# A change to a kernel

A Trainium2 kernel in raw Bass. Each change is traced through the code before it is run; then its result is given, and at the end why.

## The inputs

From the reference program:

~~~python
kernel_name = 'mk_adj_ffn_d1_adj_r2_c6b4ce'
_drawn_inputs = setup_inputs
def setup_inputs(seed: int=0):
    np.random.seed(seed)
    _w = jnp.asarray
    def _rec_inputs():
        import jax
        import jax.numpy as jnp
        _gk = jax.random.key(seed)
        x = -0.0002928 + 1 * jax.random.normal(jax.random.fold_in(_gk, 1), (32, 256, 128), jnp.float32)
        _a = jax.random.bernoulli(jax.random.fold_in(_gk, 2), 0.03125, (32, 256, 256))
        _a = jnp.logical_or(_a, jnp.swapaxes(_a, -1, -2))
        _a = jnp.logical_or(_a, jnp.eye(256, dtype=bool))
        _af = _a.astype(jnp.float32)
        adj = _af
        return (x, adj)
    x, adj = _rec_inputs()
    def _L0_gnn_setup():
        import jax, jax.numpy as jnp
        import numpy as np
        B, N, D_IN, D_OUT = (16, 512, 128, 128)
        NEG_INF = -9000000000000000.0
        LRELU_SLOPE = 0.2
        key = jax.random.key(seed)
        k1, k2, k3, k4 = jax.random.split(key, 4)
        x = jax.random.normal(k1, (B, N, D_IN), dtype=jnp.float32)
        adj_matrix = jax.random.randint(k2, (B, N, N), 0, 2).astype(jnp.float32)
        w_lim = float(np.sqrt(6.0 / (D_IN + D_OUT)))
        a_lim = float(np.sqrt(6.0 / (2 * D_OUT + 1)))
        W = jax.random.uniform(k3, (D_IN, D_OUT), minval=-w_lim, maxval=w_lim, dtype=jnp.float32)
        a = jax.random.uniform(k4, (2 * D_OUT, 1), minval=-a_lim, maxval=a_lim, dtype=jnp.float32)
        return {'x': x, 'adj_matrix': adj_matrix, 'W': W, 'a': a}
    _L0_gnn_all = _L0_gnn_setup()
    _L0_gnn_in = {k: v for k, v in _L0_gnn_all.items() if k in ('W', 'a')}
    del _L0_gnn_all
    def _L0_ffn_setup():
        import jax, jax.numpy as jnp
        import numpy as np
        TOP_K = 2
        key = jax.random.key(seed)
        ks = jax.random.split(key, 4)
        B, L, D, H, E = (8, 2048, 128, 512, 8)
        s = 0.02
        return {'x': jax.random.normal(ks[0], (B, L, D), jnp.float32), 'Wg': jax.random.normal(ks[1], (D, E), jnp.float32) * s, 'bg': jnp.zeros((E,), jnp.float32), 'W1': jax.random.normal(ks[2], (E, D, H), jnp.float32) * s, 'b1': jnp.zeros((E, H), jnp.float32), 'W2': jax.random.normal(ks[3], (E, H, D), jnp.float32) * s, 'b2': jnp.zeros((E, D), jnp.float32)}
    _L0_ffn_all = _L0_ffn_setup()
    _L0_ffn_in = {k: v for k, v in _L0_ffn_all.items() if k in ('Wg', 'bg', 'W1', 'b1', 'W2', 'b2')}
    del _L0_ffn_all
    return {'x': x, 'adj': adj, 'L0_gnn_W': _L0_gnn_in['W'], 'L0_gnn_a': _L0_gnn_in['a'], 'L0_ffn_Wg': _L0_ffn_in['Wg'], 'L0_ffn_bg': _L0_ffn_in['bg'], 'L0_ffn_W1': _L0_ffn_in['W1'], 'L0_ffn_b1': _L0_ffn_in['b1'], 'L0_ffn_W2': _L0_ffn_in['W2'], 'L0_ffn_b2': _L0_ffn_in['b2']}
def setup_inputs(seed=0):
    import zlib
    import numpy as np
    out = dict(_drawn_inputs(seed))
    spreads = {'L0_ffn_bg': (0.0, 0.1), 'L0_ffn_b1': (0.0, 0.494), 'L0_ffn_b2': (0.0, 0.1)}
    factors = {}
    for name, (base, spread) in spreads.items():
        noise = np.random.default_rng([zlib.crc32(name.encode()), seed]).standard_normal(out[name].shape)
        drawn = base * np.exp(spread * noise) if base else spread * noise
        out[name] = jnp.asarray(drawn.astype(out[name].dtype))
    for name, factor in factors.items():
        out[name] = (out[name] * factor).astype(out[name].dtype)
    return out
~~~

## The kernel

This version passes the check below. Parts that the changes do not touch are left out, as marked.

~~~python
from contextlib import ExitStack
import concourse.bass as bass
from concourse import mybir
F32 = mybir.dt.float32
F32R = mybir.dt.float32r
BF16 = mybir.dt.bfloat16
I32 = mybir.dt.int32
U32 = mybir.dt.uint32
ALU = mybir.AluOpType
ACT = mybir.ActivationFunctionType
AX = mybir.AxisListType
P = 128
G, N, D = 32, 256, 128
T = N // P
E, H, K = 8, 512, 2
C = H // P
TOK = G * N
TILES = TOK // P
ROW = D + 2
STRIDE = TOK + P
SLOTS = TOK * K // P + E
# ... lines 22 to 26 left out
EPS = 1e-5
RING = 8
CH = 8
# ... lines 30 to 39 stand in the diff
    w1_hi w2_hi w1_lo w2_lo
    cnt_ready over_ready ntile_ready ntri_ready cumend_ready comp_ready eid_ready span_ready
    spanmul_ready rowsum_ready tab_f tab_ready pads_done dummy_done
    xt_ps xt_hi xt_lo up_ps biased gelu_done gt_ps gt_hi gt_lo down_ps y_half y_full y_scaled
    first_add second_add stored passed_pool passed_dve
""".split()
def build(nc, x, adj, W, a, Wg, bg, W1, b1, W2, b2, out):
    xs = nc.dram_tensor("routed_rows", (XS_ROWS, ROW), F32, kind="Internal").ap()
    ytok = nc.dram_tensor("expert_out", (K * TOK, D), F32, kind="Internal").ap()
    x_tiles = x.rearrange("g (t p) d -> p (g t) d", p=P)
    out_tiles = out.rearrange("g (t p) d -> p (g t) d", p=P)
    adj_tiles = adj.rearrange("g (t p) j -> g p t j", p=P)
    y_tiles = ytok.rearrange("(k n p) d -> k p n d", k=K, p=P)
    with ExitStack() as ctx:
# ... lines 54 to 60 stand in the diff
        y_in = [ctx.enter_context(nc.semaphore(f"y_in{i}")) for i in range(4)]
        bank = [ctx.enter_context(nc.psum_tensor(f"bank{i}", [P, 512], F32)) for i in range(8)]
        X = sb("X", [P, TILES + 4, D])
# ... lines 64 to 66 left out
        iota_e = sb("iota_e", [P, E])
# ... lines 68 to 73 left out
        bg_rep = sb("bg_rep", [P, E])
# ... lines 75 to 77 left out
        W1hi = sb("W1hi", [P, E * H], F32R)
        W1lo = sb("W1lo", [P, E * H], F32R)
        W2hl = sb("W2hl", [P, E * C, 2, D], F32R)
# ... lines 81 to 89 stand in the diff
        dst_sb = sb("dst_sb", [P, 2, N])
        relu_sb = sb("relu_sb", [P, 2, T, N])
        mask = sb("mask", [P, 2, T, N])
        e_sb = sb("e_sb", [P, 2, T, N])
        emax = sb("emax", [P, 2, T])
        nmax = sb("nmax", [P, 2, T])
        p_sb = sb("p_sb", [P, 2, T, N])
# ... lines 97 to 105 stand in the diff
        top = sb("top", [P, 2, T, 8])
        topi = sb("topi", [P, 2, T, 8], U32)
        pick = sb("pick", [P, 2, T, K])
        gap = sb("gap", [P, 2, 4, T])
        hot = sb("hot", [P, 2, T, K, E])
        sel = sb("sel", [P, 2, T, E], BF16)
        pos = sb("pos", [P, 2, T, E])
        posm = sb("posm", [P, 2, T, K, E])
        slot = sb("slot", [P, 2, T, K], I32)
        base = sb("base", [P, E])
        base0 = sb("base0", [P, E])
        dest = sb("dest", [P, T, K])
        eps_t = sb("eps_t", [P, 1])
# ... lines 119 to 143 left out
        xt = part(RING, ROW)
        xTh = sb("xTh", [P, 2, P], F32R)
# ... lines 146 to 148 left out
        gTh = sb("gTh", [P, 2, H], F32R)
        gTl = sb("gTl", [P, 2, H], F32R)
        ya = part(2, D)
        yb = part(2, D)
        ys = part(RING, D)
# ... lines 154 to 156 left out
        def ready(eng, name, g):
            eng.wait_ge(s[name], g + 1)
        def freed(eng, name, g, depth=2):
            if not isinstance(g, int) or g >= depth:
                eng.wait_ge(s[name], g + 1 - depth)
        def alone(eng):
            eng.sem_inc(s["passed_pool" if eng is nc.gpsimd else "passed_dve"], 1)
        def steps_of(eng, start, count, unroll, lag, step):
            for i in range(start):
                step(i, i % unroll)
            with eng.Fori(start, count - unroll + 1, unroll) as i0:
                for j in range(unroll):
                    step(i0 + j, j)
            for i in range(count, count + lag):
# ... lines 171 to 186 stand in the diff
            sp.dma_start(Wg_sb[:], Wg).then_inc(s["weights_in"], 16)
            sp.dma_start(bg_rep[:], bg.rearrange("(o e) -> o e", o=1).to_broadcast([P, E])).then_inc(s["weights_in"], 16)
            load_graph(1, 1)
            sp.dma_start(W1s.rearrange("p (e h) -> p e h", e=E), W1.rearrange("e d h -> d e h")).then_inc(s["ffn_weights_in"], 16)
            sp.dma_start(W2s, W2.rearrange("e (c p) d -> p (e c) d", p=P)).then_inc(s["ffn_weights_in"], 16)
# ... lines 192 to 233 left out
        def _(pool):
# ... lines 235 to 257 left out
            pool.iota(row0[:], pattern=[[P, SLOTS]], base=0, channel_multiplier=0,
                      allow_small_or_imprecise_dtypes=True)
# ... lines 260 to 271 stand in the diff
                alone(pool)
                pool.indirect_dma_start(ytok, bass.IndirectOffsetOnAxis(ap=xt[:, b, D + 1:D + 2].bitcast(I32), axis=0),
                                        ys[:, b, :], None, bounds_check=SKIP - 1, oob_is_err=False
                                        ).then_inc(tile_out[b], 16)
            steps_of(pool, RING, SLOTS, RING, 0, send_tile)
        @block.tensor
        def _(pe):
# ... lines 279 to 284 left out
            def transpose_xhat(g, b):
                ready(pe, "xhat_ready", g)
                freed(pe, "xhat_t_sb", g, 1)
                for t in range(T):
                    m = nc.tensor.transpose(bank[0][:, t * P:(t + 1) * P], xhat[:, b, t, :], ident[:])
                m.then_inc(s["xhat_t_ps"], 1)
            def project(g, b):
# ... lines 292 to 298 left out
                nc.tensor.matmul(bank[2][:, 0:N], wa2[:], xhatT[:, b, :], start=True, stop=True).then_inc(s["dst_ps"], 1)
            def transpose_p(g, b):
                ready(pe, "p_ready", g)
                freed(pe, "p_t_sb", g, 1)
                for j in range(T):
                    for t in range(T):
                        m = nc.tensor.transpose(bank[3][:, j * N + t * P:j * N + (t + 1) * P],
                                                p_sb[:, b, t, j * P:(j + 1) * P], ident[:])
                m.then_inc(s["p_t_ps"], 1)
            def attend(g, b):
                ready(pe, "p_t_sb", g)
                freed(pe, "x1_ready", g, 1)
                for t in range(T):
                    for j in range(T):
                        m = nc.tensor.matmul(bank[4][:, t * D:(t + 1) * D], pT[:, b, j, t * P:(t + 1) * P],
                                             h_sb[:, b, j, 0:D], start=(j == 0), stop=(j == T - 1))
                m.then_inc(s["attn_ps"], 1)
            def transpose_xn(g, b):
                ready(pe, "rows_ready", g)
                freed(pe, "xn_t_sb", g, 1)
                for t in range(T):
                    m = nc.tensor.transpose(bank[5][:, t * P:(t + 1) * P], rows[:, b, t, 0, 0:D], ident[:])
                m.then_inc(s["xn_t_ps"], 1)
            def gate(g, b):
                ready(pe, "xn_t_sb", g)
                freed(pe, "logits_sb", g, 1)
                for t in range(T):
                    m = nc.tensor.matmul(bank[6][:, t * E:(t + 1) * E], xnT[:, b, t * P:(t + 1) * P], Wg_sb[:],
                                         start=True, stop=True)
                m.then_inc(s["logits_ps"], 1)
            def count(g, b):
# ... lines 330 to 335 left out
                nc.tensor.matmul(c[:, 2 * E:3 * E], ones[:], sel[:, b, 0, :], start=True, stop=False)
                nc.tensor.matmul(c[:, 2 * E:3 * E], ones[:], sel[:, b, 1, :], start=False, stop=True
# ... lines 338 to 357 stand in the diff
            pe.wait_ge(s["w1_lo"], G)
            pe.wait_ge(s["w2_lo"], G)
            def turn_x(i, b, r):
                pe.wait_ge(tile_in[r], (i - r) * 2 + 16)
                freed(pe, "xt_lo", i)
                nc.tensor.transpose(bank[b][:, 0:P], xt[:, r, 0:D], ident[:]).then_inc(s["xt_ps"], 1)
# ... lines 364 to 371 left out
                nc.tensor.matmul(o[:], xTl[:, b, :], hi, start=False, stop=True).then_inc(s["up_ps"], 1)
# ... lines 373 to 392 left out
            def expert_step(i, j):
# ... lines 394 to 400 left out
                if on(i, 3, SLOTS):
                    down(i - 3, 1 - b)
# ... lines 403 to 415 stand in the diff
                nc.scalar.activation(h_sb[:, b, :, :].rearrange("p t d -> p (t d)"), bank[1][:, 0:T * (D + 2)],
                                     ACT.Copy).then_inc(s["h_sb"], 1)
                ready(act, "dst_ps", g)
                freed(act, "e_sum", g)
                nc.scalar.activation(dst_sb[:, b, :], bank[2][:, 0:N], ACT.Copy, scale=SLOPE).then_inc(s["dst_sb"], 1)
                ready(act, "h_sb", g)
                for t in range(T):
# ... lines 423 to 436 stand in the diff
                nc.scalar.activation(dst, src, ACT.Copy).then_inc(s[done], 1)
            def gate_exp(g, b):
                ready(act, "gap_ready", g)
                nc.scalar.activation(gap[:, b, 1, :], gap[:, b, 0, :], ACT.Exp).then_inc(s["gap_exp"], 1)
            def split_weights(g):
                if isinstance(g, int) and g == 0:
                    act.wait_ge(s["ffn_weights_in"], 64)
                nc.scalar.activation(W1hi[:, bass.ds(g * P, P)], W1s[:, bass.ds(g * P, P)], ACT.Copy
                                     ).then_inc(s["w1_hi"], 1)
                nc.scalar.activation(W2hl[:, bass.ds(g, 1), 0, :].rearrange("p o d -> p (o d)"),
                                     W2s[:, bass.ds(g, 1), :].rearrange("p o d -> p (o d)"), ACT.Copy
# ... lines 448 to 502 stand in the diff
            dve.tensor_copy(base[:], base0[:]).then_inc(s["base_init"], 1)
            dve.wait_ge(s["wa_ps"], 1)
            dve.tensor_scalar(Waug[:, D:D + 2], bank[1][:, 0:2], 1.0 - SLOPE, None, ALU.mult).then_inc(s["wrep_ready"], 1)
            dve.tensor_copy(Waug[:, 0:D], Wsb[:]).then_inc(s["wa_sb"], 1)
# ... lines 507 to 558 stand in the diff
                for t in range(T):
# ... lines 560 to 669 stand in the diff
            dve.tensor_copy(base_i[:], base[0:1, :]).then_inc(s["tab_f"], 1)
            dve.wait_ge(s["cnt_ready"], 1)
            dve.tensor_tensor(over[:], cnt[:].rearrange("o (e x) -> o e x", x=1).to_broadcast([1, E, TILES]),
# ... lines 673 to 695 left out
            dve.tensor_scalar(eid_i[:, 0:SLOTS], eid[:], float(E - 1), None, ALU.min).then_inc(s["tab_f"], 1)
            dve.wait_ge(s["rowsum_ready"], 1)
            dve.tensor_tensor(row_i[:, 0:SLOTS], rowsum[:], row0[:], ALU.add).then_inc(s["tab_f"], 1)
            dve.wait_ge(s["tab_f"], 3)
# ... lines 700 to 705 stand in the diff
                                      ).then_inc(s["xt_lo"], 1)
                if on(i, 1, SLOTS):
                    n, q = i - 1, 1 - b
                    e = dve.value_load(eid_i[0:1, bass.ds(n, 1)], min_val=0, max_val=E - 1)
                    ready(dve, "up_ps", n)
                    freed(dve, "gelu_done", n)
# ... lines 712 to 733 stand in the diff
                dve.wait_ge(y_in[c % 4], 32 * (c // 4 + 1))
                dve.tensor_tensor(xc, xc, ybuf[:, (c % 4) * 2, :], ALU.add).then_inc(s["first_add"], 1)
                dve.wait_ge(s["first_add"], c + 1)
                dve.tensor_tensor(xc, xc, ybuf[:, (c % 4) * 2 + 1, :], ALU.add).then_inc(s["second_add"], 1)
# ... lines 738 to 753 left out
~~~

## The check

Each version is built for the chip and then run in the instruction-level simulator with its race detector on. The run must end, and the outputs must be finite and agree with the reference within bounds. A version can fail by a data race, a semaphore race, a deadlock, NaN or inf, wrong values, a read of memory that it has not written, or a refusal by the build. The simulator fills memory that was never written with NaN and refuses most reads of bytes that still belong to an earlier tile. The race detector takes semaphore waits and drains, with what follows from them, as order. Queue order serves between TensorE's matmuls and transposes, except in the row-tile case below; on another engine it does not order a compute instruction's write after an earlier compute instruction's read, whatever the distance. It also counts as data races, when nothing orders them, two engines on one PSUM bank and 32-partition quadrant, reads included; two matmuls from different row tiles of one tiling mode into one bank and quadrant; and two Pool instructions in which different Q7 cores both read or both write the same 16 partitions, the cores being counted from each operand's start partition. A wait on an engine's compute instruction covers its earlier compute instructions. Most reads of SBUF or PSUM bytes last written under another tensor's name are refused, padding included.

## Change 1, to the kernel above

~~~diff
--- before.py
+++ after.py
@@ -30,10 +30,10 @@
 NCH = TILES // CH
 SEMAPHORES = """
     consts_made ident_zero weights_in ffn_weights_in wt_ps wt_sb wa_ps wa_sb wrep_ready
-    ln1_stats ln1_mv ln1_log ln1_root ln1_n1 ln1_n2 ln1_rstd xhat_ready
-    xhat_t_ps xhat_t_sb h_ps dst_ps h_sb dst_sb relu_sb
+    ln1_stats ln2_stats moments_ready log_ready root_ready newton1 newton2 rstd_ready
+    shift_ready xhat_ready xhat_t_ps xhat_t_sb h_ps dst_ps h_sb dst_sb relu_sb
     mask_ready e_sum e_max negmax_ready p_ready rinv_ready p_t_ps p_t_sb attn_ps
-    x1_ready ln2_stats ln2_mv ln2_log ln2_root ln2_n1 ln2_n2 ln2_rstd rows_ready
+    x1_ready rows_ready
     xn_t_ps xn_t_sb logits_ps logits_sb top_ready index_ready picks_ready gap_ready gap_exp
     gate_den gate_first gates_ready onehot_ready sel_ready count_ps pos_ready posmask_ready
     slots_ready base_ready dest_ready dest_moved base_init dest_init
@@ -54,7 +54,8 @@
         def sb(name, shape, dt=F32):
             return ctx.enter_context(nc.sbuf_tensor(name, shape, dt))
         s = {n: ctx.enter_context(nc.semaphore(n)) for n in SEMAPHORES}
-        graph_in = [ctx.enter_context(nc.semaphore(f"graph_in{i}")) for i in range(2)]
+        x_in = [ctx.enter_context(nc.semaphore(f"x_in{i}")) for i in range(2)]
+        adj_in = [ctx.enter_context(nc.semaphore(f"adj_in{i}")) for i in range(2)]
         rows_sent = [ctx.enter_context(nc.semaphore(f"rows_sent{i}")) for i in range(2)]
         tile_in = [ctx.enter_context(nc.semaphore(f"tile_in{i}")) for i in range(RING)]
         tile_out = [ctx.enter_context(nc.semaphore(f"tile_out{i}")) for i in range(RING)]
@@ -81,9 +82,10 @@
         W1s = Wstage[:, 0, :]
         W2s = Wstage[:, 1, :].rearrange("p (b d) -> p b d", d=D)
         adj_sb = sb("adj_sb", [P, 2, T, N])
-        st1 = sb("st1", [P, 2, T, 6])
-        mv1 = sb("mv1", [P, 2, T, 2])
-        rt1 = sb("rt1", [P, 2, 4, T])
+        stat = sb("stat", [P, 2, 2, T, 6])
+        mean_var = sb("mean_var", [P, 2, 2, T, 2])
+        root = sb("root", [P, 2, 4, 2, T])
+        shift = sb("shift", [P, 2, T])
         xhat = sb("xhat", [P, 2, T, D])
         xhatT = sb("xhatT", [P, 2, N])
         h_sb = sb("h_sb", [P, 2, T, D + 2])
@@ -97,9 +99,6 @@
         psums = sb("psums", [P, 2, T])
         rinv = sb("rinv", [P, 2, T])
         pT = sb("pT", [P, 2, T, N])
-        st2 = sb("st2", [P, 2, T, 6])
-        mv2 = sb("mv2", [P, 2, T, 2])
-        rt2 = sb("rt2", [P, 2, 4, T])
         rows = sb("rows", [P, 2, T, K, ROW])
         xnT = sb("xnT", [P, 2, N])
         lg = sb("lg", [P, 2, T, E])
@@ -171,16 +170,21 @@
                 step(i, i % unroll)
         def on(i, lag, count):
             return not isinstance(i, int) or 0 <= i - lag < count
-        LAST = 4
-        FIRST = 6
+        def norms(u):
+            if not isinstance(u, int):
+                return slice(0, 2)
+            return slice(0 if u < G else 1, 2 if u >= 3 else 1)
+        LAST = 5
+        FIRST = 8
         block = ctx.enter_context(nc.Block())
         @block.sync
         def _(sp):
             def load_graph(g, b):
+                freed(sp, "ln1_stats", g)
+                sp.dma_start(X[:, bass.ds(g * T, T), :], x_tiles[:, bass.ds(g * T, T), :]).then_inc(x_in[b], 16)
                 freed(sp, "mask_ready", g)
                 sp.dma_start(adj_sb[:, b, :, :], adj_tiles[bass.ds(g, 1)].rearrange("o p t j -> (o p) t j")
-                             ).then_inc(graph_in[b], 16)
-                sp.dma_start(X[:, bass.ds(g * T, T), :], x_tiles[:, bass.ds(g * T, T), :]).then_inc(graph_in[b], 16)
+                             ).then_inc(adj_in[b], 16)
             load_graph(0, 0)
             sp.dma_start(Wsb[:], W).then_inc(s["weights_in"], 16)
             sp.dma_start(a_sb[:], a.rearrange("(k o) x -> o (k x)", k=2), allow_slow_non_contiguous=True).then_inc(s["weights_in"], 16)
@@ -260,12 +264,32 @@
             pool.iota(dest[:], pattern=[[P, T], [TOK, K]], base=0, channel_multiplier=1,
                       allow_small_or_imprecise_dtypes=True).then_inc(s["consts_made"], 1)
             def send_rows(g, b):
+                if not isinstance(g, int) or g >= 2:
+                    pool.wait_ge(rows_sent[b], (g - b) * 32)
+                if not isinstance(g, int) or g >= 1:
+                    pool.wait_ge(s["dest_moved"], g)
+                alone(pool)
+                pool.tensor_copy(rows[:, b, :, :, D + 1].bitcast(I32), dest[:]).then_inc(s["dest_ready"], 1)
+                ready(pool, "w1_hi", g)
+                alone(pool)
+                pool.tensor_tensor(W1lo[:, bass.ds(g * P, P)], W1s[:, bass.ds(g * P, P)],
+                                   W1hi[:, bass.ds(g * P, P)].bitcast(F32), ALU.subtract).then_inc(s["w1_lo"], 1)
+                ready(pool, "w2_hi", g)
+                alone(pool)
+                pool.tensor_tensor(W2hl[:, bass.ds(g, 1), 1, :].rearrange("p o d -> p (o d)"),
+                                   W2s[:, bass.ds(g, 1), :].rearrange("p o d -> p (o d)"),
+                                   W2hl[:, bass.ds(g, 1), 0, :].rearrange("p o d -> p (o d)").bitcast(F32),
+                                   ALU.subtract).then_inc(s["w2_lo"], 1)
+                ready(pool, "dest_ready", g)
+                alone(pool)
+                pool.tensor_scalar(dest[:], dest[:], float(N), None, ALU.add).then_inc(s["dest_moved"], 1)
                 ready(pool, "slots_ready", g)
                 alone(pool)
                 for t in range(T):
                     for k in range(K):
                         pool.indirect_dma_start(xs, bass.IndirectOffsetOnAxis(ap=slot[:, b, t, k:k + 1], axis=0),
                                                 rows[:, b, t, k, :], None).then_inc(rows_sent[b], 16)
+            pool.wait_ge(s["consts_made"], 1)
             steps_of(pool, 2, G, 2, 0, send_rows)
             def send_tile(i, b):
                 ready(pool, "y_scaled", i)
@@ -338,20 +362,20 @@
                                  ).then_inc(s["count_ps"], 1)
             def first_layer(i, j):
                 b = j % 2
-                if on(i, 0, G):
-                    transpose_xhat(i, b)
+                if on(i, 3, G):
+                    transpose_p(i - 3, 1 - b)
                 if on(i, 4, G):
-                    count(i - 4, b)
-                if on(i, 2, G):
-                    transpose_p(i - 2, b)
+                    transpose_xn(i - 4, b)
+                if on(i, 1, G):
+                    transpose_xhat(i - 1, 1 - b)
+                if on(i, 5, G):
+                    count(i - 5, 1 - b)
                 if on(i, 3, G):
-                    transpose_xn(i - 3, 1 - b)
-                if on(i, 0, G):
-                    project(i, b)
-                if on(i, 3, G):
-                    gate(i - 3, 1 - b)
-                if on(i, 2, G):
-                    attend(i - 2, b)
+                    attend(i - 3, 1 - b)
+                if on(i, 4, G):
+                    gate(i - 4, b)
+                if on(i, 1, G):
+                    project(i - 1, 1 - b)
             steps_of(pe, FIRST, G, 2, LAST, first_layer)
             pe.wait_ge(s["tab_ready"], 1)
             pe.wait_ge(s["base_ready"], G)
@@ -403,13 +427,26 @@
             steps_of(pe, RING, SLOTS, RING, 3, expert_step)
         @block.scalar
         def _(act):
+            nc.scalar.preload_act_table_set("natural_log_exp_and_others")
             act.wait_ge(s["wt_ps"], 1)
             nc.scalar.activation(WT[:], bank[0][:, 0:P], ACT.Copy).then_inc(s["wt_sb"], 1)
-            def root(g, b, mv, rt, stats, log, done):
-                ready(act, stats, g)
-                nc.scalar.activation(rt[:, b, 0, :], mv[:, b, :, 1], ACT.Ln, bias=eps_t[:, 0:1]).then_inc(s[log], 1)
-                ready(act, log, g)
-                nc.scalar.activation(rt[:, b, 1, :], rt[:, b, 0, :], ACT.Exp, scale=-0.5).then_inc(s[done], 1)
+            def roots(u, b, step):
+                n = norms(u)
+                if step == 0:
+                    ready(act, "moments_ready", u)
+                    nc.scalar.activation(root[:, b, 0, n, :], mean_var[:, b, n, :, 1], ACT.Ln, bias=eps_t[:, 0:1]
+                                         ).then_inc(s["log_ready"], 1)
+                else:
+                    ready(act, "log_ready", u)
+                    nc.scalar.activation(root[:, b, 1, n, :], root[:, b, 0, n, :], ACT.Exp, scale=-0.5
+                                         ).then_inc(s["root_ready"], 1)
+            def norm1(g, b):
+                ready(act, "shift_ready", g)
+                freed(act, "xhat_t_ps", g)
+                for t in range(T):
+                    m = nc.scalar.activation(xhat[:, b, t, :], X[:, bass.ds(g * T + t, 1), :].rearrange("p o d -> p (o d)"),
+                                             ACT.Identity, bias=shift[:, b, t:t + 1], scale=root[:, b, 2, 0, t:t + 1])
+                m.then_inc(s["xhat_ready"], 1)
             def take_scores(g, b):
                 ready(act, "h_ps", g)
                 freed(act, "attn_ps", g)
@@ -423,14 +460,15 @@
                     m = nc.scalar.activation(relu_sb[:, b, t, :], bank[2][:, 0:N], ACT.Relu,
                                              bias=h_sb[:, b, t, D:D + 1], scale=1.0 - SLOPE)
                 m.then_inc(s["relu_sb"], 1)
-            def exps(g, b):
-                ready(act, "negmax_ready", g)
-                freed(act, "p_t_ps", g)
-                freed(act, "rinv_ready", g)
-                for t in range(T):
-                    m = nc.scalar.activation(p_sb[:, b, t, :], e_sb[:, b, t, :], ACT.Exp, bias=nmax[:, b, t:t + 1],
-                                             accum_out=psums[:, b, t:t + 1])
-                m.then_inc(s["p_ready"], 1)
+            def exps(g, b, t):
+                if t == 0:
+                    ready(act, "negmax_ready", g)
+                    freed(act, "p_t_ps", g)
+                    freed(act, "rinv_ready", g)
+                m = nc.scalar.activation(p_sb[:, b, t, :], e_sb[:, b, t, :], ACT.Exp, bias=nmax[:, b, t:t + 1],
+                                         accum_out=psums[:, b, t:t + 1])
+                if t == T - 1:
+                    m.then_inc(s["p_ready"], 1)
             def copy_out(g, b, ps, dst, src, done, user):
                 ready(act, ps, g)
                 freed(act, user, g)
@@ -448,55 +486,55 @@
                                      ).then_inc(s["w2_hi"], 1)
             def first_layer(i, j):
                 b = j % 2
+                if on(i, 1, G + 3):
+                    roots(i - 1, 1 - b, 0)
                 if on(i, 3, G):
-                    root(i - 3, 1 - b, mv2, rt2, "ln2_mv", "ln2_log", "ln2_root")
-                if on(i, 0, G):
-                    root(i, b, mv1, rt1, "ln1_mv", "ln1_log", "ln1_root")
+                    exps(i - 3, 1 - b, 0)
+                if on(i, 1, G + 3):
+                    roots(i - 1, 1 - b, 1)
+                if on(i, 3, G):
+                    exps(i - 3, 1 - b, 1)
                 if on(i, 2, G):
-                    exps(i - 2, b)
+                    take_scores(i - 2, b)
+                if on(i, 3, G):
+                    copy_out(i - 3, 1 - b, "p_t_ps", pT[:, 1 - b, :, :].rearrange("p j n -> p (j n)"), bank[3][:],
+                             "p_t_sb", "attn_ps")
+                if on(i, 5, G):
+                    gate_exp(i - 5, 1 - b)
                 if on(i, 1, G):
-                    take_scores(i - 1, 1 - b)
-                if on(i, 0, G):
-                    copy_out(i, b, "xhat_t_ps", xhatT[:, b, :], bank[0][:, 0:N], "xhat_t_sb", "dst_ps")
+                    norm1(i - 1, 1 - b)
                 if on(i, 4, G):
-                    gate_exp(i - 4, b)
-                if on(i, 2, G):
-                    copy_out(i - 2, b, "p_t_ps", pT[:, b, :, :].rearrange("p j n -> p (j n)"), bank[3][:],
-                             "p_t_sb", "attn_ps")
-                if on(i, 3, G):
-                    copy_out(i - 3, 1 - b, "xn_t_ps", xnT[:, 1 - b, :], bank[5][:, 0:N], "xn_t_sb", "logits_ps")
-                if on(i, 4, G):
-                    split_weights(i - 4)
+                    copy_out(i - 4, b, "xn_t_ps", xnT[:, b, :], bank[5][:, 0:N], "xn_t_sb", "logits_ps")
+                if on(i, 1, G):
+                    copy_out(i - 1, 1 - b, "xhat_t_ps", xhatT[:, 1 - b, :], bank[0][:, 0:N], "xhat_t_sb", "dst_ps")
+                if on(i, 5, G):
+                    split_weights(i - 5)
             steps_of(act, FIRST, G, 2, LAST, first_layer)
             def expert_step(i, j):
                 b = j % 2
-                if on(i, 4, SLOTS):
-                    n, r = i - 4, (j - 4) % RING
+                if on(i, 0, SLOTS):
+                    ready(act, "xt_ps", i)
+                    freed(act, "up_ps", i)
+                    nc.scalar.activation(xTh[:, b, :], bank[b][:, 0:P], ACT.Copy).then_inc(s["xt_hi"], 1)
+                if on(i, 5, SLOTS):
+                    n, r = i - 5, (j - 5) % RING
                     ready(act, "y_full", n)
                     if isinstance(i, int):
                         if n >= RING:
                             act.wait_ge(tile_out[r], n // RING * 16)
-                    elif j >= 4:
-                        act.wait_ge(tile_out[r], (i - j) * 2)
                     else:
-                        before_loop_round(i, j, r)
-                    nc.scalar.activation(ys[:, r, :], yb[:, b, :], ACT.Copy, scale=xt[:, r, D:D + 1]
+                        act.wait_ge(tile_out[r], (i - j) * 2 - (0 if j >= 5 else 16))
+                    nc.scalar.activation(ys[:, r, :], yb[:, 1 - b, :], ACT.Copy, scale=xt[:, r, D:D + 1]
                                          ).then_inc(s["y_scaled"], 1)
-                if on(i, 0, SLOTS):
-                    ready(act, "xt_ps", i)
-                    freed(act, "up_ps", i)
-                    nc.scalar.activation(xTh[:, b, :], bank[b][:, 0:P], ACT.Copy).then_inc(s["xt_hi"], 1)
+                if on(i, 2, SLOTS):
+                    ready(act, "gt_ps", i - 2)
+                    freed(act, "down_ps", i - 2)
+                    nc.scalar.activation(gTh[:, b, :], bank[4 + b][:], ACT.Copy).then_inc(s["gt_hi"], 1)
                 if on(i, 1, SLOTS):
                     ready(act, "biased", i - 1)
                     freed(act, "gt_ps", i - 1)
                     nc.scalar.activation(g_sb[:, 1 - b, :], hb[:, 1 - b, :], ACT.Gelu).then_inc(s["gelu_done"], 1)
-                if on(i, 2, SLOTS):
-                    ready(act, "gt_ps", i - 2)
-                    freed(act, "down_ps", i - 2)
-                    nc.scalar.activation(gTh[:, b, :], bank[4 + b][:], ACT.Copy).then_inc(s["gt_hi"], 1)
-            def before_loop_round(i, j, r):
-                act.wait_ge(tile_out[r], (i - j) * 2 - 16)
-            steps_of(act, 2 * RING, SLOTS, RING, 4, expert_step)
+            steps_of(act, 2 * RING, SLOTS, RING, 5, expert_step)
         @block.vector
         def _(dve):
             dve.wait_ge(s["consts_made"], 1)
@@ -507,52 +545,58 @@
             dve.tensor_copy(wa2[:], bank[1][:, 1:2].to_broadcast([P, P])).then_inc(s["wrep_ready"], 1)
             dve.wait_ge(s["wa_sb"], 1)
             dve.wait_ge(s["base_init"], 1)
-            def stats(g, b, src, st, mv, n_stats, n_mv):
-                for t in range(T):
-                    m = dve.bn_stats(st[:, b, t, :], src(t))
-                m.then_inc(s[n_stats], 1)
-                ready(dve, n_stats, g)
+            def xg(g, t):
+                return X[:, bass.ds(g * T + t, 1), :].rearrange("p o d -> p (o d)")
+            def stats(g, b, norm, done, t):
+                m = dve.bn_stats(stat[:, b, norm, t, :], xg(g, t))
+                if t == T - 1:
+                    m.then_inc(s[done], 1)
+            def moments(i, b):
+                n = norms(i)
+                if n.start == 0:
+                    ready(dve, "ln1_stats", i)
+                if n.stop == 2:
+                    ready(dve, "ln2_stats", i - 3)
                 alone(dve)
-                for t in range(T):
-                    m = dve.bn_aggr(mv[:, b, t, :], st[:, b, t, :])
-                m.then_inc(s[n_mv], 1)
-            def newton(g, b, mv, rt, name):
-                ready(dve, f"{name}_root", g)
-                ready(dve, f"{name}_mv", g)
-                dve.scalar_tensor_tensor(out=rt[:, b, 2, :], in0=mv[:, b, :, 1], scalar=EPS, in1=rt[:, b, 1, :],
-                                         op0=ALU.add, op1=ALU.mult).then_inc(s[f"{name}_n1"], 1)
-                ready(dve, f"{name}_n1", g)
-                dve.scalar_tensor_tensor(out=rt[:, b, 3, :], in0=rt[:, b, 2, :], scalar=-0.5, in1=rt[:, b, 1, :],
-                                         op0=ALU.mult, op1=ALU.mult).then_inc(s[f"{name}_n2"], 1)
-                ready(dve, f"{name}_n2", g)
-                dve.scalar_tensor_tensor(out=rt[:, b, 2, :], in0=rt[:, b, 3, :], scalar=1.5, in1=rt[:, b, 1, :],
-                                         op0=ALU.add, op1=ALU.mult).then_inc(s[f"{name}_rstd"], 1)
-                ready(dve, f"{name}_rstd", g)
-            def norm1(g, b):
-                newton(g, b, mv1, rt1, "ln1")
-                freed(dve, "xhat_t_ps", g)
-                for t in range(T):
-                    m = dve.tensor_scalar(xhat[:, b, t, :], X[:, bass.ds(g * T + t, 1), :].rearrange("p o d -> p (o d)"),
-                                          mv1[:, b, t, 0:1], rt1[:, b, 2, t:t + 1], ALU.subtract, ALU.mult)
-                m.then_inc(s["xhat_ready"], 1)
-            def norm2(g, b, r):
-                newton(g, b, mv2, rt2, "ln2")
-                if not isinstance(g, int) or g >= 2:
-                    dve.wait_ge(rows_sent[b], (g - r) * 32)
-                for t in range(T):
-                    m = dve.tensor_scalar(rows[:, b, t, :, 0:D],
-                                          X[:, bass.ds(g * T + t, 1), :].to_broadcast([P, K, D]),
-                                          mv2[:, b, t, 0:1], rt2[:, b, 2, t:t + 1], ALU.subtract, ALU.mult)
-                m.then_inc(s["rows_ready"], 1)
-            def scores(g, b):
+                for q in range(n.start, n.stop):
+                    for t in range(T):
+                        m = dve.bn_aggr(mean_var[:, b, q, t, :], stat[:, b, q, t, :])
+                m.then_inc(s["moments_ready"], 1)
+            def newton(u, b, step):
+                n = norms(u)
+                src, dst, num, op, done, wait = [
+                    (mean_var[:, b, n, :, 1], 2, EPS, ALU.add, "newton1", "root_ready"),
+                    (root[:, b, 2, n, :], 3, -0.5, ALU.mult, "newton2", "newton1"),
+                    (root[:, b, 3, n, :], 2, 1.5, ALU.add, "rstd_ready", "newton2")][step]
+                ready(dve, wait, u)
+                dve.scalar_tensor_tensor(out=root[:, b, dst, n, :], in0=src, scalar=num, in1=root[:, b, 1, n, :],
+                                         op0=op, op1=ALU.mult).then_inc(s[done], 1)
+            def make_shift(g, b):
+                ready(dve, "rstd_ready", g)
+                dve.scalar_tensor_tensor(out=shift[:, b, :], in0=mean_var[:, b, 0, :, 0], scalar=-1.0,
+                                         in1=root[:, b, 2, 0, :], op0=ALU.mult, op1=ALU.mult
+                                         ).then_inc(s["shift_ready"], 1)
+            def norm2(g, b, t, u):
+                if t == 0:
+                    ready(dve, "rstd_ready", g + 3)
+                    if not isinstance(g, int) or g >= 2:
+                        dve.wait_ge(rows_sent[b], (g - b) * 32)
+                m = dve.tensor_scalar(rows[:, b, t, :, 0:D], X[:, bass.ds(g * T + t, 1), :].to_broadcast([P, K, D]),
+                                      mean_var[:, u, 1, t, 0:1], root[:, u, 2, 1, t:t + 1], ALU.subtract, ALU.mult)
+                if t == T - 1:
+                    m.then_inc(s["rows_ready"], 1)
+            def make_mask(g, b):
+                dve.wait_ge(adj_in[b], (g - b) * 8 + 16)
                 freed(dve, "e_max", g)
                 dve.tensor_scalar(mask[:, b, :, :], adj_sb[:, b, :, :], 0.0, NEG, ALU.is_le, ALU.mult
                                   ).then_inc(s["mask_ready"], 1)
+            def sum_scores(g, b):
                 ready(dve, "relu_sb", g)
                 freed(dve, "p_ready", g)
-                for t in range(T):
-                    m = dve.tensor_tensor(e_sb[:, b, t, :], relu_sb[:, b, t, :], dst_sb[:, b, :], ALU.add)
-                m.then_inc(s["e_sum"], 1)
+                dve.tensor_tensor(e_sb[:, b, :, :], relu_sb[:, b, :, :],
+                                  dst_sb[:, b, :].rearrange("p (x n) -> p x n", x=1).to_broadcast([P, T, N]), ALU.add
+                                  ).then_inc(s["e_sum"], 1)
+            def mask_scores(g, b):
                 ready(dve, "e_sum", g)
                 ready(dve, "mask_ready", g)
                 alone(dve)
@@ -560,110 +604,154 @@
                     m = dve.tensor_tensor_reduce(e_sb[:, b, t, :], e_sb[:, b, t, :], mask[:, b, t, :], 1.0, -3.0e38,
                                                  ALU.add, ALU.max, emax[:, b, t:t + 1])
                 m.then_inc(s["e_max"], 1)
+            def negate_max(g, b):
                 ready(dve, "e_max", g)
                 dve.tensor_scalar(nmax[:, b, :], emax[:, b, :], -1.0, None, ALU.mult).then_inc(s["negmax_ready"], 1)
-            def residual(g, b):
+            def invert_sums(g, b):
                 ready(dve, "p_ready", g)
                 dve.reciprocal(rinv[:, b, :], psums[:, b, :]).then_inc(s["rinv_ready"], 1)
-                ready(dve, "rinv_ready", g)
-                ready(dve, "attn_ps", g)
-                for t in range(T):
-                    xg = X[:, bass.ds(g * T + t, 1), :].rearrange("p o d -> p (o d)")
-                    m = dve.scalar_tensor_tensor(out=xg, in0=bank[4][:, t * D:(t + 1) * D], scalar=rinv[:, b, t:t + 1],
-                                                 in1=xg, op0=ALU.mult, op1=ALU.add)
-                m.then_inc(s["x1_ready"], 1)
-                ready(dve, "x1_ready", g)
-                alone(dve)
-                stats(g, b, lambda t: X[:, bass.ds(g * T + t, 1), :].rearrange("p o d -> p (o d)"),
-                      st2, mv2, "ln2_stats", "ln2_mv")
-            def top_two(g, b):
+            def residual(g, b, t):
+                if t == 0:
+                    ready(dve, "rinv_ready", g)
+                    ready(dve, "attn_ps", g)
+                m = dve.scalar_tensor_tensor(out=xg(g, t), in0=bank[4][:, t * D:(t + 1) * D],
+                                             scalar=rinv[:, b, t:t + 1], in1=xg(g, t), op0=ALU.mult, op1=ALU.add)
+                if t == T - 1:
+                    m.then_inc(s["x1_ready"], 1)
+            def add_gate_bias(g, b):
                 ready(dve, "logits_ps", g)
-                for t in range(T):
-                    m = dve.tensor_tensor(lg[:, b, t, :], bank[6][:, t * E:(t + 1) * E], bg_rep[:], ALU.add)
-                m.then_inc(s["logits_sb"], 1)
+                dve.tensor_tensor(lg[:, b, :, :], bank[6][:, 0:T * E].rearrange("p (t e) -> p t e", t=T),
+                                  bg_rep[:].rearrange("p (x e) -> p x e", x=1).to_broadcast([P, T, E]), ALU.add
+                                  ).then_inc(s["logits_sb"], 1)
+            def top_values(g, b):
                 ready(dve, "logits_sb", g)
                 alone(dve)
                 for t in range(T):
                     m = dve.max(top[:, b, t, :], lg[:, b, t, :])
                 m.then_inc(s["top_ready"], 1)
+            def top_indices(g, b):
                 ready(dve, "top_ready", g)
                 alone(dve)
+                dve.tensor_tensor(gap[:, b, 0, :], top[:, b, :, 1], top[:, b, :, 0], ALU.subtract
+                                  ).then_inc(s["gap_ready"], 1)
                 for t in range(T):
                     m = dve.max_index(topi[:, b, t, :], top[:, b, t, :], lg[:, b, t, :])
                 m.then_inc(s["index_ready"], 1)
-                dve.tensor_tensor(gap[:, b, 0, :], top[:, b, :, 1], top[:, b, :, 0], ALU.subtract
-                                  ).then_inc(s["gap_ready"], 1)
+            def copy_picks(g, b):
                 ready(dve, "index_ready", g)
                 dve.tensor_copy(pick[:, b, :, :], topi[:, b, :, 0:K]).then_inc(s["picks_ready"], 1)
+            def one_hot(g, b):
+                ready(dve, "picks_ready", g)
+                dve.tensor_tensor(hot[:, b, :, :, :].rearrange("p t k e -> p (t k) e"),
+                                  iota_e[:].rearrange("p (x e) -> p x e", x=1).to_broadcast([P, T * K, E]),
+                                  pick[:, b, :, :].rearrange("p t (k x) -> p (t k) x", x=1).to_broadcast([P, T * K, E]),
+                                  ALU.is_equal).then_inc(s["onehot_ready"], 1)
             def select(g, b):
-                ready(dve, "picks_ready", g)
-                for t in range(T):
-                    for k in range(K):
-                        m = dve.tensor_scalar(hot[:, b, t, k, :], iota_e[:], pick[:, b, t, k:k + 1], None, ALU.is_equal)
-                m.then_inc(s["onehot_ready"], 1)
                 ready(dve, "onehot_ready", g)
                 freed(dve, "count_ps", g)
                 dve.tensor_tensor(sel[:, b, :, :], hot[:, b, :, 0, :], hot[:, b, :, 1, :], ALU.add
                                   ).then_inc(s["sel_ready"], 1)
-            def place(g, b):
-                ready(dve, "gap_exp", g)
-                dve.tensor_scalar(gap[:, b, 2, :], gap[:, b, 1, :], 1.0, None, ALU.add).then_inc(s["gate_den"], 1)
-                ready(dve, "gate_den", g)
-                dve.reciprocal(rows[:, b, :, 0, D], gap[:, b, 2, :]).then_inc(s["gate_first"], 1)
-                ready(dve, "gate_first", g)
-                dve.tensor_tensor(rows[:, b, :, 1, D], rows[:, b, :, 0, D], gap[:, b, 1, :], ALU.mult
-                                  ).then_inc(s["gates_ready"], 1)
-                dve.tensor_copy(rows[:, b, :, :, D + 1].bitcast(I32), dest[:]).then_inc(s["dest_ready"], 1)
-                ready(dve, "dest_ready", g)
-                dve.tensor_scalar(dest[:], dest[:], float(N), None, ALU.add).then_inc(s["dest_moved"], 1)
-                ready(dve, "count_ps", g)
-                if not isinstance(g, int) or g >= 1:
-                    dve.wait_ge(s["base_ready"], g)
-                for t in range(T):
-                    m = dve.tensor_tensor(pos[:, b, t, :], bank[7][:, t * E:(t + 1) * E], base[:], ALU.add)
-                m.then_inc(s["pos_ready"], 1)
-                ready(dve, "pos_ready", g)
-                dve.tensor_tensor(base[:], bank[7][:, 2 * E:3 * E], base[:], ALU.add).then_inc(s["base_ready"], 1)
-                for k in range(K):
-                    m = dve.tensor_tensor(posm[:, b, :, k, :], hot[:, b, :, k, :], pos[:, b, :, :], ALU.mult)
-                m.then_inc(s["posmask_ready"], 1)
-                ready(dve, "posmask_ready", g)
-                ready(dve, "gates_ready", g)
-                ready(dve, "dest_moved", g)
-                with nc.allow_low_precision(reason="a sum of one row number and zeros, all whole"):
-                    dve.tensor_reduce(slot[:, b, :, :], posm[:, b, :, :, :], AX.X, ALU.add).then_inc(s["slots_ready"], 1)
-            def split_weights(g):
-                ready(dve, "w1_hi", g)
-                dve.tensor_tensor(W1lo[:, bass.ds(g * P, P)], W1s[:, bass.ds(g * P, P)],
-                                  W1hi[:, bass.ds(g * P, P)].bitcast(F32), ALU.subtract).then_inc(s["w1_lo"], 1)
-                ready(dve, "w2_hi", g)
-                dve.tensor_tensor(W2hl[:, bass.ds(g, 1), 1, :].rearrange("p o d -> p (o d)"),
-                                  W2s[:, bass.ds(g, 1), :].rearrange("p o d -> p (o d)"),
-                                  W2hl[:, bass.ds(g, 1), 0, :].rearrange("p o d -> p (o d)").bitcast(F32),
-                                  ALU.subtract).then_inc(s["w2_lo"], 1)
+            def gates(g, b, step):
+                if step == 0:
+                    ready(dve, "gap_exp", g)
+                    dve.tensor_scalar(gap[:, b, 2, :], gap[:, b, 1, :], 1.0, None, ALU.add).then_inc(s["gate_den"], 1)
+                if step == 1:
+                    ready(dve, "gate_den", g)
+                    dve.reciprocal(rows[:, b, :, 0, D], gap[:, b, 2, :]).then_inc(s["gate_first"], 1)
+                if step == 2:
+                    ready(dve, "gate_first", g)
+                    dve.tensor_tensor(rows[:, b, :, 1, D], rows[:, b, :, 0, D], gap[:, b, 1, :], ALU.mult
+                                      ).then_inc(s["gates_ready"], 1)
+            def place(g, b, step):
+                if step == 0:
+                    ready(dve, "count_ps", g)
+                    if not isinstance(g, int) or g >= 1:
+                        dve.wait_ge(s["base_ready"], g)
+                    dve.tensor_tensor(pos[:, b, :, :], bank[7][:, 0:T * E].rearrange("p (t e) -> p t e", t=T),
+                                      base[:].rearrange("p (x e) -> p x e", x=1).to_broadcast([P, T, E]), ALU.add
+                                      ).then_inc(s["pos_ready"], 1)
+                if step == 1:
+                    ready(dve, "pos_ready", g)
+                    dve.tensor_tensor(base[:], bank[7][:, 2 * E:3 * E], base[:], ALU.add).then_inc(s["base_ready"], 1)
+                    for t in range(T):
+                        m = dve.tensor_tensor(posm[:, b, t, :, :], hot[:, b, t, :, :],
+                                              pos[:, b, t:t + 1, :].to_broadcast([P, K, E]), ALU.mult)
+                    m.then_inc(s["posmask_ready"], 1)
+                if step == 2:
+                    ready(dve, "posmask_ready", g)
+                    ready(dve, "gates_ready", g)
+                    if not isinstance(g, int) or g >= 2:
+                        dve.wait_ge(rows_sent[b], (g - b) * 32)
+                    with nc.allow_low_precision(reason="a sum of one row number and zeros, all whole"):
+                        dve.tensor_reduce(slot[:, b, :, :], posm[:, b, :, :, :], AX.X, ALU.add
+                                          ).then_inc(s["slots_ready"], 1)
             def first_layer(i, j):
                 b = j % 2
+                c = 1 - b
+                roots_on, norm_on, score_on = on(i, 1, G + 3), on(i, 1, G), on(i, 2, G)
+                sum_on, row_on, route_on = on(i, 3, G), on(i, 4, G), on(i, 5, G)
+                if roots_on:
+                    newton(i - 1, c, 0)
+                if score_on:
+                    make_mask(i - 2, b)
+                if roots_on:
+                    newton(i - 1, c, 1)
+                if route_on:
+                    add_gate_bias(i - 5, c)
+                if roots_on:
+                    newton(i - 1, c, 2)
+                if route_on:
+                    top_values(i - 5, c)
+                if norm_on:
+                    make_shift(i - 1, c)
+                if route_on:
+                    top_indices(i - 5, c)
+                if row_on:
+                    norm2(i - 4, b, 0, c)
+                if route_on:
+                    copy_picks(i - 5, c)
+                if row_on:
+                    norm2(i - 4, b, 1, c)
+                if route_on:
+                    one_hot(i - 5, c)
+                if score_on:
+                    sum_scores(i - 2, b)
+                if route_on:
+                    select(i - 5, c)
+                if score_on:
+                    mask_scores(i - 2, b)
+                if route_on:
+                    gates(i - 5, c, 0)
+                if sum_on:
+                    invert_sums(i - 3, c)
+                if route_on:
+                    gates(i - 5, c, 1)
+                if score_on:
+                    negate_max(i - 2, b)
+                if route_on:
+                    place(i - 5, c, 0)
+                if sum_on:
+                    residual(i - 3, c, 0)
+                if route_on:
+                    gates(i - 5, c, 2)
+                if sum_on:
+                    residual(i - 3, c, 1)
+                if route_on:
+                    place(i - 5, c, 1)
                 if on(i, 0, G):
-                    dve.wait_ge(graph_in[b], (i - b) * 16 + 32)
+                    dve.wait_ge(x_in[b], (i - b) * 8 + 16)
                     alone(dve)
-                    stats(i, b, lambda t: X[:, bass.ds(i * T + t, 1), :].rearrange("p o d -> p (o d)"),
-                          st1, mv1, "ln1_stats", "ln1_mv")
-                if on(i, 4, G):
-                    top_two(i - 4, b)
-                if on(i, 0, G):
-                    norm1(i, b)
-                if on(i, 4, G):
-                    select(i - 4, b)
-                if on(i, 3, G):
-                    norm2(i - 3, 1 - b, 1 - b)
-                if on(i, 1, G):
-                    scores(i - 1, 1 - b)
-                if on(i, 4, G):
-                    place(i - 4, b)
-                if on(i, 2, G):
-                    residual(i - 2, b)
-                if on(i, 4, G):
-                    split_weights(i - 4)
+                    stats(i, b, 0, "ln1_stats", 0)
+                    stats(i, b, 0, "ln1_stats", 1)
+                if route_on:
+                    place(i - 5, c, 2)
+                if sum_on:
+                    ready(dve, "x1_ready", i - 3)
+                    alone(dve)
+                    stats(i - 3, b, 1, "ln2_stats", 0)
+                    stats(i - 3, b, 1, "ln2_stats", 1)
+                if on(i, 0, G + 3):
+                    moments(i, b)
             steps_of(dve, FIRST, G, 2, LAST, first_layer)
             dve.wait_ge(s["base_ready"], G)
             dve.tensor_tensor(cnt[:], base[0:1, :], base0[0:1, :], ALU.subtract).then_inc(s["cnt_ready"], 1)
@@ -700,6 +788,10 @@
             dve.nop().then_inc(s["tab_ready"], 1)
             def expert_step(i, j):
                 b = j % 2
+                if on(i, 3, SLOTS):
+                    ready(dve, "gt_hi", i - 3)
+                    dve.tensor_tensor(gTl[:, 1 - b, :], bank[5 - b][:], gTh[:, 1 - b, :].bitcast(F32), ALU.subtract
+                                      ).then_inc(s["gt_lo"], 1)
                 if on(i, 0, SLOTS):
                     ready(dve, "xt_hi", i)
                     dve.tensor_tensor(xTl[:, b, :], bank[b][:, 0:P], xTh[:, b, :].bitcast(F32), ALU.subtract
@@ -712,22 +804,18 @@
                     dve.tensor_tensor(hb[:, q, :], bank[2 + q][:],
                                       b1_rep[:, bass.ds(e, 1), :].rearrange("p o h -> p (o h)"), ALU.add
                                       ).then_inc(s["biased"], 1)
-                if on(i, 2, SLOTS):
-                    ready(dve, "gt_hi", i - 2)
-                    dve.tensor_tensor(gTl[:, b, :], bank[4 + b][:], gTh[:, b, :].bitcast(F32), ALU.subtract
-                                      ).then_inc(s["gt_lo"], 1)
-                if on(i, 3, SLOTS):
-                    n, q = i - 3, 1 - b
+                if on(i, 4, SLOTS):
+                    n = i - 4
                     e = dve.value_load(eid_i[0:1, bass.ds(n, 1)], min_val=0, max_val=E - 1)
                     ready(dve, "down_ps", n)
-                    dve.tensor_tensor(ya[:, q, :], bank[6 + q][:, 0:D],
+                    dve.tensor_tensor(ya[:, b, :], bank[6 + b][:, 0:D],
                                       b2_rep[:, bass.ds(e, 1), :].rearrange("p o h -> p (o h)"), ALU.add
                                       ).then_inc(s["y_half"], 1)
                     ready(dve, "y_half", n)
                     freed(dve, "y_scaled", n)
-                    dve.tensor_tensor(yb[:, q, :], bank[6 + q][:, D:2 * D], ya[:, q, :], ALU.add
+                    dve.tensor_tensor(yb[:, b, :], bank[6 + b][:, D:2 * D], ya[:, b, :], ALU.add
                                       ).then_inc(s["y_full"], 1)
-            steps_of(dve, RING, SLOTS, RING, 3, expert_step)
+            steps_of(dve, RING, SLOTS, RING, 4, expert_step)
             ybuf = Wstage[:].rearrange("p k (c n) -> p (k c) n", c=4)
             for c in range(NCH):
                 xc = X[:, c * CH:(c + 1) * CH, :].rearrange("p n d -> p (n d)")
~~~

### Trace

1. Hunks in order.
   - Semaphores: the ln1/ln2 chains become one chain, from `moments_ready` to `rstd_ready`, plus `shift_ready`. `graph_in` splits into `x_in` and `adj_in`.
   - Buffers: `stat`, `mean_var`, `root` and `shift` replace the st/mv/rt pairs.
   - `norms(u)`, `LAST = 5`, `FIRST = 8` and `load_graph` change.
   - Pool takes over the destination column, `dest`, and the `W1lo`/`W2hl` low parts.
   - PE lags and order change. ACT gains a table preload, paired roots, `norm1`, split `exps` and a new expert order.
   - DVE work is interleaved, with broadcasts replacing loops. DVE expert lags become 3 for `gTl` and 4 for `ya`/`yb`.

2. Loads. Each x load adds 16 to `x_in[b]`. `(i - b) * 8 + 16` gives 16 at i=0, 32 at i=2, 32 at i=3 and 256 at i=31 (b=1), the sixteenth load. Can load g+2 feed the wait for g? `freed(sp, "ln1_stats", g)` holds load g until stats(g-2) ended, which is past that wait. `adj_in` has the same arithmetic and `mask_ready` guards both its count and its buffer. mask(g-2) runs in DVE trip g and mask(g) in trip g+2, so the SP order x then adj forms no cycle.

3. Loop bounds. G=32: integers 0..7, then i0=8..30 by 2, then 32..36. `on(i, 1, G + 3)` ends at i=35 (unit 34) and `on(i, 5, G)` ends at 36 (graph 31). Inside the loop units are at least 7 and at most 31, so the symbolic `slice(0, 2)` is right. Unit 2 uses only norm 0, unit 3 uses both, and units 32..34 use norm 1 only. `moments` at i=3 waits `ln2_stats` 1, from stats(0,…,1) just before it.

4. Parity of the shared unit. Trip i writes `stat[b,0]` for graph i and `stat[b,1]` for graph i-3. Trip i+1 runs `newton(i, c)` with c equal to the old b, and `norm2(i+1-4, …, u=c)` reads that unit's norm 1. Its wait `rstd_ready` at g+3 is unit i. The indices agree.

5. Is reuse of these small buffers ordered, since DVE queue order does not protect a write after a read?
   - At trip i, `newton(i-1, 0)` waits `root_ready` i. ACT reached that after `moments_ready` i, so moments(i-2) is finished before stats(i) writes `stat[b,0]`.
   - `mean_var[b]` was last read by ACT Ln(i-2), newton(i-2), make_shift(i-2) and norm2 in trip i-1. The `newton1` wait in trip i covers all the DVE ones, and `root_ready` covers ACT.
   - `root[c,2]` and `shift[c]` were last read by ACT norm1(i-3) in ACT trip i-2 and, for norm 1 of `root[c,2]`, by norm2 in DVE trip i-2, both before roots(i-1), whose completion DVE awaits.
   - `root[c,1]` is written by Exp after `moments_ready` for unit i-1, later than every newton of unit i-3.

6. `norm1` on ACT. scale is rstd and bias is -mean*rstd, so the value is (x-mean)*rstd. The rstd and x bytes are ordered by `shift_ready`, after DVE's `x_in` wait. `xhat` reuse is held by `xhat_t_ps`. Could residual overwrite X first? residual(g) runs in trip g+3, and DVE awaited `relu_sb`(g), which ACT issues after norm1(g), in trip g+2.

7. Pool block. Four DMAs per graph add 64 to `rows_sent[b]`. `(g - b) * 32` is 64 for g=2 and g=3 and 128 for g=4: exactly the earlier uses. The copy into column D+1 follows that wait, and DVE writes only columns 0:D and D, so no bytes are shared. `dest` is copied, `dest_ready` is awaited, it moves by 256, and the next copy awaits `dest_moved` g. The initial iota is awaited through `consts_made`. Graph g+2's DMAs need `slots_ready`, which follows both DVE waits on `rows_sent`, so those counts are not ambiguous.
   - The DMA also reads gates and rows: `slots_ready` comes after `gates_ready` and the earlier `rows_ready`.
   - All operands start at partition 0 in SBUF, so each Q7 core keeps its partitions. Across instructions RAW is waited (`dest_ready`, `dest_moved`).

8. Weight splits. 32 chunks of 128 cover E*H=4096, and W2 has 32 blocks. Who guarantees W1s for Pool? ACT's `ffn_weights_in` wait precedes `w1_hi`. PE still awaits both low counters at 32. Removing DVE's `w1_hi` waits removes no reuse cover used above. The later `ybuf` loads' waits are left out; Pool's tile sends come after its reads of `Wstage`.

9. Cycle test of trip i.
   - DVE starts with roots(i-1), fed by its own trip i-1. `add_gate_bias`(i-5) needs the gate from PE trip i-1.
   - `sum_scores`(i-2) needs ACT take_scores, whose inputs are PE trip i-1.
   - PE transpose_p(i-3) needs `exps`, whose maximum was made in DVE trip i-1. transpose_xn(i-4) needs norm2, earlier in DVE trip i. transpose_xhat(i-1) needs ACT norm1, after gate_exp(i-5), which needs only `gap_ready`, early in DVE.
   - count(i-5) needs `sel_ready`, issued before `place(…,0)`. attend(i-3) then feeds residual. No link points back. The opening lines of `project` and `count` are left out and unchanged.
   - Pool: norm2(g+2) in DVE trip g+6 needs Pool(g), which needs `w1_hi` at the end of ACT trip g+5. That is earlier.

10. PSUM and broadcasts. `add_gate_bias` reads bank 6 columns 0:16 and one SBUF tensor, held by `logits_sb` depth 1. `pos` reads bank 7 plus `base`; `base` is rewritten only after `pos_ready`. Bank 4 reuse waits `x1_ready`, which only the second residual raises. `hot` is [P,4,8] from iota [P,1,8] and pick [P,4,1], index t*2+k on both sides. `posm[t]` is [P,2,8] times pos[t] broadcast over k. Values match the old loops.

11. Attention reuse. `exps` places its waits at t=0 and its increment at t=1. `e_sb` is held by `p_ready` depth 2, `mask` by `e_max`, `psums` by `rinv_ready`, and nmax by the earlier `p_ready` wait. The rows that PE read for g are rewritten in trip g+6, after DVE awaited `logits_ps`(g).

12. Expert phase.
   - SLOTS=136. `gTl` n=i-3 has parity 1-b: bank 4+(1-b)=`bank[5 - b]`. `ya`/`yb` n=i-4 have parity b and bank 6+b. ACT reads `yb[1-b]` for n=i-5. All match.
   - `tile_out`: n=8 waits 16. At i0=16, j=5, n=16, slot 0, the wait is 32, two sends. At j=4, n=15, slot 7, the wait is 16, one send. At i=140, n=135, slot 7, the wait is 256, sixteen sends. Correct.
   - ACT gt_hi(i-2) now precedes gelu(i-1), but `gt_ps`(i-2) needs the gelu of ACT trip i-1. y_full(i-4) needs y_scaled(i-6), ACT trip i-1. PE down(i-3) needs gt_lo(i-3), first in DVE trip i. `gTl` reuse is covered by gt_hi, which waited `down_ps` two back. No cycle; the middle of PE `expert_step` is left out.
   - Reload of an `xt` slot is 8 behind while the scale is read 5 behind, so progress holds.

13. Table preload. The set name has both ln and exp per the Trainium skill's ScalarE page, and cheap functions such as identity are in every set. The builder's call is not described there, which leaves a small doubt. Rounding of norm1 changes only in the last bits.

14. Weighing. No printed line gives a fault. The riskiest new access is Pool's write to `rows[:, b, :, :, D + 1]` beside DVE writes and outgoing DMAs; `pool.wait_ge(rows_sent[b], (g - b) * 32)` and the `dest_ready` wait close it. The forecast is a pass, with remaining doubt in unseen waits and the preload call.

Verdict before the run: it passes the check (chance of passing: 82 in 100).

### Result

The version passed the check.

## Why change 1 passed

A near version failed with a data race:

~~~text
RaceCondition: Single-core race (core 0)
READ(dest) without proper synchronization with prior op WRITE(dest) which is Pool instruction #22, but this READ is only synchronized with Pool instructions through #12.
Prior Instruction I-597 :  PL Iota out=[dt.float32@dest_set:[[4, 128], [1, 4]]] pattern=[[128, 2], [8192, 2]] base=0 channel_multiplier=1  update:S[consts_made]++1
Current Instruction I-599 :  PL TensorCopy out=[dt.int32@rows_set+129:[[1040, 128], [130, 4]]] in=[dt.float32@dest_set:[[4, 128], [1, 4]]]  update:S[dest_ready]++1
~~~

From that version to this one:

~~~diff
--- before.py
+++ after.py
@@ -290,4 +290,5 @@
                         pool.indirect_dma_start(xs, bass.IndirectOffsetOnAxis(ap=slot[:, b, t, k:k + 1], axis=0),
                                                 rows[:, b, t, k, :], None).then_inc(rows_sent[b], 16)
+            pool.wait_ge(s["consts_made"], 1)
             steps_of(pool, 2, G, 2, 0, send_rows)
             def send_tile(i, b):
~~~

The easiest place to break was Pool's first read of `dest`. The change moves `rows[:, b, :, :, D + 1].bitcast(I32), dest[:]` from Vector to Pool. On Vector the read stood behind `dve.wait_ge(s["consts_made"], 1)`. On Pool the writer, the `pool.iota(dest[:], ...)` that increments `consts_made`, sits on the same queue, and at g=0 `send_rows` skips both guards in front of the copy: `rows_sent` needs g at least 2, `dest_moved` g at least 1.

The line that orders the pair is `pool.wait_ge(s["consts_made"], 1)` before `steps_of(pool, 2, G, 2, 0, send_rows)`. Without that one line the near version fails: the message names the Iota I-597 writing `dest` and the TensorCopy I-599 reading it, synchronized with Pool only through #12 while the writer is #22.

The rule comes from the message: Pool program order does not order a read after an earlier Pool write. The Trainium skill's GPSIMD page gives a wait on the producer's semaphore as needed where a different core wrote the partitions. Here both operands start at partition 0, so each core reads what it wrote, and that page does not claim stale bytes for this pair. Later copies are held by `dest_moved`.

On a chip. No chip run of this version is shown, and a pass in the simulator leaves that open.

The trace in hindsight. The forecast was right. Step 7 decided it: it states that the initial iota is awaited through `consts_made`, the very line whose absence makes the near version fail. Step 14 names the `rows` column as the riskiest access rather than `dest`, a ranking and not a false fact. The pass settles step 13's doubt whether the build accepts the preload call. Step 8 left the `ybuf` loads' waits open and steps 9 and 12 rested partly on left-out PE lines; the pass shows no fault there in the simulator.

To carry over. When work moves to another engine, check that its first read of a buffer is still behind a wait on the initial writer, even when that writer is an earlier Pool instruction on the same queue.
